# A change to a kernel

A Trainium2 kernel in raw Bass. Each change is traced through the code before it is run; then its result is given, and at the end why.

## The inputs

From the reference program:

~~~python
kernel_name = 'mk_conv_seq_d4_conv_nchw16_r4_045031'
~~~

The reference program's inputs, by name, type and shape:

~~~text
x: float32 [16, 16, 32, 32]
L0_conv_pn_g: float32 [1024]
L0_conv_pn_b: float32 [1024]
L0_conv_Wqk_p: float32 [1024, 2048]
L0_conv_Wv_p: float32 [1024, 1024]
L0_conv_conv_p_w: float32 [128, 1, 3, 3]
L0_conv_conv_p_b: float32 [128]
L0_conv_Wout_p: float32 [1024, 1024]
L0_conv_pln_g: float32 [1024]
L0_conv_pln_b: float32 [1024]
L0_conv_Wqk_w: float32 [1024, 2048]
L0_conv_wn_g: float32 [16384]
L0_conv_wn_b: float32 [16384]
L0_conv_Wv_w: float32 [16384, 1024]
L0_conv_conv_w_w: float32 [128, 1, 3, 3]
L0_conv_conv_w_b: float32 [128]
L0_conv_Wout_w: float32 [1024, 16384]
L1_conv_w1: float32 [16, 16, 3, 3]
L1_conv_b1: float32 [16]
L1_conv_w2: float32 [16, 16, 3, 3]
L1_conv_b2: float32 [16]
L2_conv_w1: float32 [16, 16, 3, 3]
L2_conv_b1: float32 [16]
L2_conv_w2: float32 [16, 16, 3, 3]
L2_conv_b2: float32 [16]
L3_conv_alpha_param: float32 []
L3_conv_beta_param: float32 []
~~~

## The kernel

This version passes the check below. Parts that the changes do not touch are left out, as marked.

~~~python
from contextlib import ExitStack
import concourse.bass as bass
from concourse import mybir
F32 = mybir.dt.float32
FR = mybir.dt.float32r
ALU = mybir.AluOpType
ACT = mybir.ActivationFunctionType
AX = mybir.AxisListType
P = 128
B, C, S = 16, 16, 32
HEADS = 8
PS = 8
PPW = S // PS
TOK = B * PPW * PPW
PD = PS * PS * C
WD = S * S * C
DH = PD // HEADS
KC = PD // P
TT = TOK // P
NBLK = TT * HEADS
BL = B // TT
G = 4
RG = S // G
WP = S + 2
ROWF = WP * B
ROW = S * B
NSLOT = 4
SLOTF = KC * 1024
PREFIX = ["q", "V0", "V1", "k", "V2", "V3", "V4", "v", "V5", "V6", "V7", "wq", "wk", "o"]
NV = WD // P // KC
NO = WD // 1024
V_FIRST = 8
STEPS = 10
NCH = 4
SLOTS = STEPS * NCH
LOOP_FROM = NCH + 3
LOOPS = (SLOTS + 1 - LOOP_FROM) // NCH
LOOP_END = LOOP_FROM + NCH * LOOPS
LN_EPS, D_EPS, DT = 1e-5, 1e-6, 0.01
NCONV = 4
WB = 8
WAVES = S // WB
QUAD = 32
def columns(w, layer):
    return (0 if w == 0 else WB * w - 1 - layer), (S if w == WAVES - 1 else WB * (w + 1) - 1 - layer)
def convs_after(s):
    if s == NO - 1:
        return [(WAVES - 1, layer) for layer in range(NCONV)]
    return [(w, s - G + 1 - G * w) for w in range(WAVES - 1) if 0 <= s - G + 1 - G * w < NCONV]
def halo_rows(eng, copy, shifts, w, layer, source, waits, halo_sem):
    a_, b_ = columns(w, layer)
    src, halo = source
    at = slice(a_ * B, b_ * B)
    cols = lambda part, g0, g1, dw: src[part, g0:g1, a_ + dw:b_ + dw, :].rearrange("p g w b -> p g (w b)")
    for semaphore, count in waits:
        eng.wait_ge(semaphore, count)
    for dw in shifts:
        copy(halo[dw * QUAD:(dw + 1) * QUAD, 1:G, at], cols(slice(P - QUAD, P), 0, G - 1, dw)).then_inc(halo_sem, 1)
    for n, dw in enumerate(shifts):
        eng.wait_ge(halo_sem, (w * NCONV + layer) * 2 * len(shifts) + n + 1)
        copy(halo[dw * QUAD:dw * QUAD + C, 0:G - 1, at], cols(slice(0, C), 1, G, dw)).then_inc(halo_sem, 1)
def pairs_done(w, layer, h):
    return (w * NCONV // 2 + layer // 2) * 2 + h + 1
PARAMS = [("pn_g", KC), ("pn_b", KC), ("pln_g", KC), ("pln_b", KC), ("wn_g", P), ("wn_b", P),
# ... lines 65 to 70 left out
NPARAM = _at
UX = ((1, "SV"), (-1, "-SV"))
UY = ((0, "2DV"), (1, "DV"), (-1, "DV"))
UXY = ((2, "DS"), (1, "2DS"), (-1, "-2DS"), (-2, "-DS"))
UYY = ((0, "6DD"), (1, "4DD"), (-1, "4DD"), (2, "DD"), (-2, "DD"))
UXX = ((0, "-2SS"), (2, "SS"), (-2, "SS"))
MATS = ["SV", "-SV", "DV", "2DV", "SS", "-2SS", "DS", "2DS", "-2DS", "-DS", "DD", "4DD", "6DD", "-2DD"]
PW = S + 4
PROW = PW * B
NVM = 2 * len(MATS) * P
def build(nc, x_patch, x_window, x_conv, params, wqk_p, wv_p, wout_p, wqk_w, wv_w, wout_w,
          conv_band, conv_halo, vmats, edge, y_rows, out):
    with ExitStack() as ctx:
        def sb(name, cols):
            return ctx.enter_context(nc.sbuf_tensor(name, [P, cols], F32))
        def sem(name):
            return ctx.enter_context(nc.semaphore(name))
        with ExitStack() as shared:
            vmr = shared.enter_context(nc.sbuf_tensor("vmr", [P, NVM], FR))
            u_parts = shared.enter_context(nc.sbuf_tensor("u_parts", [P, 2 * NCH * PROW], FR))
        ring = sb("ring", NSLOT * SLOTF)
# ... lines 92 to 102 left out
        small = sb("small", 896)
        bank = ctx.enter_context(nc.psum_tensor("bank", [P, 8, 512], F32))
        def par(name):
            a, b = COL[name]
            return prm[:, a:b]
        ident = par("ident")
        slot = [ring[:, r * SLOTF:(r + 1) * SLOTF].rearrange("p (k n) -> p k n", k=KC) for r in range(NSLOT)]
        fl = reg_a[:, :].rearrange("p (k t) -> p k t", k=KC)
        prob = reg_a[:, :].rearrange("p (i k) -> p i k", i=NBLK)
        sq = reg_b[:, :].rearrange("p (k t) -> p k t", k=KC)
        prob_t = reg_b[:, :].rearrange("p (i q) -> p i q", i=NBLK)
        q_t = reg_c[:, :].rearrange("p (h t) -> p h t", h=HEADS)
        rows = reg_c[:, :].rearrange("p (t e) -> p t e", t=TT)
# ... lines 116 to 121 left out
        xa4 = xa[:, :].rearrange("p (g w b) -> p g w b", g=G, b=B)
        xb4 = reg_d[:, :].rearrange("p (g w b) -> p g w b", g=G, b=B)
        at = [0]
        def sm(cols):
            at[0] += cols
            return small[:, at[0] - cols:at[0]]
# ... lines 128 to 133 left out
        logit, lmax, wexp, wwt, omd, fct, line, ds, nds = (sm(2) for _ in range(9))
# ... lines 135 to 137 left out
        wft = sm(KC * 2 * B)
        ld_patch, ld_prm, ld_win, ld_img = sem("ld_patch"), sem("ld_prm"), sem("ld_win"), sem("ld_img")
        ld_slot = [sem(f"ld_slot{r}") for r in range(NSLOT)]
        ld_band, ld_vm = sem("ld_band"), sem("ld_vm")
        pe = {n: sem("pe_" + n) for n in (
            "slot_used", "patch_mean", "patch_var", "win_mean", "pool", "win_var", "pl_mean", "pl_var", "qkv",
            "scores", "vt", "pt", "attn", "out", "ds", "conv", "fld1", "fld2", "edge")}
        ve = {n: sem("ve_" + n) for n in (
            "order", "consts", "patch_part", "patch_centred", "fl", "win_sums", "win_centred", "win_sq_sums", "xw", "pl_sums",
            "pl_sq_sums", "pln", "negmax", "prob", "pf", "dsl", "stage", "conv", "bank_turn", "img",
            "clip1", "clip2", "slope", "outer", "cross", "kh", "cliph", "diff", "clipd", "u", "pad", "fin", "u0", "halo")}
        ac = {n: sem("ac_" + n) for n in (
            "order", "patch_sq", "patch_std", "fl", "win_sq", "win_std", "pl_std", "qkv", "vt", "exp", "pt", "rows",
            "wwk", "wv", "conv", "evac1", "sqr", "lnw", "psq", "w15", "lnd", "inv", "beta", "x3", "hi", "halo")}
        po = {n: sem("po_" + n) for n in ("zero", "stat", "bandz", "vm", "padz", "lo", "cxy", "m", "absum", "hn", "nk")}
        st_rows, ld_u, st_out = sem("st_rows"), [sem(f"ld_u{x}") for x in range(NCH)], sem("st_out")
        block = ctx.enter_context(nc.Block())
        stat = reg_e
        STATF = KC * B + B
        stat_v = [reg_e[:, 1024 + m * STATF:1024 + (m + 1) * STATF] for m in range(4)]
        CB = (RG + 2) * C
        bands = reg_c[:, 0:3 * NCONV * CB].rearrange("p (m n) -> p m n", n=CB)
        hmats = xw[:, 0:2 * NCONV * P].rearrange("p (m n) -> p m n", n=P)
        halo_of = {0: reg_e[:, :].rearrange("p (g n) -> p g n", g=G), 1: reg_f[:, :].rearrange("p (g n) -> p g n", g=G)}
        def halo_source(layer):
            return (xa4, halo_of[0]) if layer % 2 == 0 else (xb4, halo_of[1])
        def halo_waits(w, layer):
            if layer == 0:
                return [(ve["stage"], G * (w + 1)), (po["zero"], 4)]
            before = ve if layer % 2 == 0 else ac
            return [(before["conv"], pairs_done(w, layer - 1, 1))]
        la = [NVM + 2 * NCH * PROW]
        def arena(cols):
            la[0] += cols
            return ring[:, la[0] - cols:la[0]]
        u = [reg_a[:, x * PROW:(x + 1) * PROW] for x in range(3)] + [reg_g[:, 0:PROW]]
        u3 = lambda c: u[c].rearrange("p (w b) -> p w b", b=B)
        x3 = arena(NCH * ROW).rearrange("p (x n) -> p x n", x=NCH)
        edge_m = arena(P)
        dual = lambda cols: [arena(cols) for _ in range(2)]
        u_hi = [u_parts[:, c * PROW:(c + 1) * PROW] for c in range(NCH)]
        u_lo = [u_parts[:, (NCH + c) * PROW:(NCH + c + 1) * PROW] for c in range(NCH)]
        u_in = lambda c: u3(c)[:, 2:S + 2, :]
        vm = ring[:, la[0]:la[0] + NVM]
        fld = dual(5 * ROW)
        sqs = dual(3 * ROW)
        cxy, mxy, slope = dual(ROW), dual(ROW), dual(ROW)
        ab, abs_ = dual(2 * ROW), dual(ROW)
        num = dual(2 * ROW)
        lnw = [arena(ROW)] * 2
        den, inv = dual(2 * ROW), dual(2 * ROW)
        kh = num
        hb, dif = ([reg_b[:, n * ROW:(n + 1) * ROW] for n in ns] for ns in ((0, 1), (2, 3)))
        assert la[0] <= NSLOT * SLOTF
        def result(x):
            return kh[x // 2][:, (x % 2) * ROW:(x % 2 + 1) * ROW]
        def mat(name, first):
            n = MATS.index(name) + (0 if first else len(MATS))
            return vmr[:, n * P:(n + 1) * P]
        def slot_ready(eng, k):
            eng.wait_ge(ld_slot[k % NSLOT], 16 * (k // NSLOT + 1))
        k0 = len(PREFIX)
        k1 = k0 + NV - V_FIRST
        U_PREFIX = V_FIRST + 2
        U_V = U_PREFIX + NV - V_FIRST
        U_ALL = U_V + NO
        released, n_v = [], 0
        for kind in PREFIX:
# ... lines 206 to 213 left out
        def _(sp):
            sp.dma_start(reg_a[:, :], x_patch).then_inc(ld_patch, 16)
            sp.dma_start(xw[:, 0:P * B], x_window).then_inc(ld_win, 16)
            vslot = 0
            for k, kind in enumerate(PREFIX + ["V"] * NSLOT):
                if k >= NSLOT:
                    sp.wait_ge(*released[k - NSLOT])
                if kind in ("q", "k"):
                    n0 = 0 if kind == "q" else PD
# ... lines 223 to 229 left out
                else:
                    src = wv_w[vslot].rearrange("p (k n) -> p k n", k=KC)
                    vslot += 1
                sp.dma_start(slot[k % NSLOT], src).then_inc(ld_slot[k % NSLOT], 16)
            with sp.Fori(1, (NV - V_FIRST) // NSLOT) as i:
                for m in range(NSLOT):
                    sp.wait_ge(pe["slot_used"], i * NSLOT + (U_PREFIX + m - NSLOT + 1))
                    r = (k0 + m) % NSLOT
                    sp.dma_start(ring[:, r * SLOTF:(r + 1) * SLOTF], wv_w[i * NSLOT + (V_FIRST + m)]).then_inc(ld_slot[r], 16)
            with sp.Fori(0, NO // NSLOT) as i:
                for m in range(NSLOT):
                    sp.wait_ge(pe["slot_used"], i * NSLOT + (U_V + m - NSLOT + 1))
                    r = (k1 + m) % NSLOT
                    sp.dma_start(ring[:, r * SLOTF:(r + 1) * SLOTF], wout_w[i * NSLOT + m]).then_inc(ld_slot[r], 16)
            for part, (w, done) in enumerate(((WAVES - 2, columns(WAVES - 2, NCONV - 1)[1]), (WAVES - 1, S))):
                a_ = 0 if part == 0 else columns(WAVES - 1, NCONV - 1)[0]
                for g in range(G):
                    sp.wait_ge(ve["conv"], pairs_done(w, NCONV - 1, g // 2))
                    sp.dma_start(y_rows[:, g * RG:(g + 1) * RG, a_ * B:done * B].rearrange("c r n -> r c n"),
                                 xa4[:, g, 1 + a_:1 + done, :].rearrange("p w b -> p (w b)")).then_inc(st_rows, 16)
                sp.wait_ge(st_rows, 16 * G * (part + 1))
                if part == 0:
                    sp.wait_ge(po["padz"], 2)
                for x in range(NCH):
                    sp.dma_start(u[x][:, (2 + a_) * B:(2 + done) * B],
                                 y_rows[x * 4:(x + 1) * 4, :, a_ * B:done * B].rearrange("c h n -> (c h) n")).then_inc(ld_u[x], 16)
                if part == 0:
                    sp.wait_ge(pe["slot_used"], U_ALL)
                    sp.dma_start(vm, vmats).then_inc(ld_vm, 16)
                    sp.dma_start(edge_m, edge).then_inc(ld_vm, 16)
            for x in range(NCH):
                sp.wait_ge(ve["fin"], x + 1)
                sp.dma_start(out[x * P:(x + 1) * P, :], result(x)).then_inc(st_out, 16)
            sp.wait_ge(st_out, 16 * NCH)
        @block.tensor
        def _(te):
            def used(ins):
                ins.then_inc(pe["slot_used"], 1)
            def all_sum(dst, src, ready, value, signal):
                te.wait_ge(ready, value)
                te.matmul(dst, ones[:, :], src, start=True, stop=True).then_inc(pe[signal], 1)
            def project_t(k, first, between=None):
                slot_ready(te, k)
                for h in range(HEADS):
# ... lines 274 to 280 left out
                            te.wait_ge(ac["fl"], c + 1)
                        ins = te.matmul(bank[:, 4 + n % 2, (h % 2) * TOK:(h % 2 + 1) * TOK],
                                        slot[k % NSLOT][:, c, h * DH:(h + 1) * DH], fl[:, c, :],
                                        start=(c == 0), stop=(c == KC - 1))
                    if h % 2 == 1:
                        ins.then_inc(pe["qkv"], 1)
            def thin(k, lhs, b_, n0, start, stop):
                for c in range(KC):
                    for j in range(4):
                        ins = te.matmul(bank[32 * j:32 * j + 32, b_, n0:n0 + 256], lhs(c),
                                        slot[k % NSLOT][:, c, 256 * j:256 * j + 256],
                                        start=start and c == 0, stop=stop and c == KC - 1, skip_group_check=True)
                return ins
            def v_slot(s):
                k = PREFIX.index(f"V{s}")
                slot_ready(te, k)
                used(thin(k, lambda c: xw[:, (s * KC + c) * B:(s * KC + c) * B + 2 * B], 7, 0, s == 0, False))
# ... lines 298 to 301 left out
            te.wait_ge(ve["win_sums"], 2)
            te.matmul(bank[:, 3, :], par("pool"), reg_g[:, 0:512], start=True, stop=True).then_inc(pe["pool"], 1)
            all_sum(bank[:, 1, 0:TOK], patch_part2, ve["patch_part"], 2, "patch_var")
            def window_sums():
                te.wait_ge(ve["patch_centred"], 1)
                all_sum(bank[:, 0, 0:B], wsq_sum, ve["win_sq_sums"], 1, "win_var")
                all_sum(bank[:, 1, 0:B], pl_sum, ve["pl_sums"], 1, "pl_mean")
# ... lines 309 to 368 left out
            for n in range(4):
# ... lines 370 to 372 left out
                for c in range(HEADS):
                    ins = te.matmul(bank[:, 4 + n % 2, :], pf_t[:, t * HEADS + c, :],
                                    slot[ko % NSLOT][:, c, half * 512:(half + 1) * 512], start=(c == 0), stop=(c == HEADS - 1))
                ins.then_inc(pe["out"], 1)
            te.wait_ge(ve["dsl"], 2)
            te.matmul(bank[:, 3, 0:64], reg_b[:, 0:P], ident.rearrange("p (g b) -> p g b", g=G)[:, :, 0:B],
                      start=True, stop=True).then_inc(pe["ds"], 1)
            with te.Fori(0, (NV - V_FIRST) // NSLOT) as i:
                for m in range(NSLOT):
                    te.wait_ge(ld_slot[(k0 + m) % NSLOT], i * 16 + 16 * ((k0 + m) // NSLOT + 1))
                    te.wait_ge(po["stat"], i * NSLOT + (m + 1))
                    used(thin(k0 + m, lambda c: stat_v[m][:, c * B:(c + 2) * B], 7, 0, False, False))
            def conv(w, layer):
                a_, b_ = columns(w, layer)
                src, halo = halo_source(layer)
                out_ = lambda g: bank[:, g, 0:(b_ - a_) * B]
                for g in range(G):
                    if layer % 2:
                        te.wait_ge(ac["conv"], pairs_done(w, layer - 1, g // 2))
                    elif layer:
                        te.wait_ge(ve["conv"], pairs_done(w, layer - 1, g // 2))
                    elif w:
                        te.wait_ge(ve["conv"], pairs_done(w - 1, NCONV - 1, g // 2))
                    for dw in range(3):
                        te.matmul(out_(g), bands[:, layer * 3 + dw, C:C + P],
                                  src[:, g, a_ + dw:b_ + dw, :], start=(dw == 0), stop=False)
                te.wait_ge(ac["halo"], 2 * (w * NCONV + layer + 1))
                te.wait_ge(ve["halo"], 4 * (w * NCONV + layer + 1))
                for g in range(G):
                    te.matmul(out_(g), hmats[0:6 * C, layer + (NCONV if g == G - 1 else 0), :], halo[0:6 * C, g, a_ * B:b_ * B],
                              start=False, stop=True).then_inc(pe["conv"], 1)
            for s_ in range(NO):
                i, m = s_ // NSLOT, s_ % NSLOT
                te.wait_ge(ld_slot[(k1 + m) % NSLOT], 16 * i + 16 * ((k1 + m) // NSLOT + 1))
                te.wait_ge(ve["bank_turn"], s_ + 1)
                used(thin(k1 + m, lambda c: wft[:, c * 2 * B:(c + 1) * 2 * B], 4 + m, 0, True, True))
                for w, layer in convs_after(s_):
                    if layer == 0:
                        te.wait_ge(ve["stage"], G * (w + 1))
                    if (w, layer) == (0, 0):
                        te.wait_ge(ld_band, 16 * (RG + 9))
                    conv(w, layer)
            def stencil(dst, c, first, terms, ends):
                last = None
                for part in (u_hi[c], u_lo[c]):
                    p3 = part.rearrange("p (w b) -> p w b", b=B)
                    for n, (off, m) in enumerate(terms):
                        last = te.matmul(dst, mat(m, first), p3[:, 2 + off:2 + off + S, :],
                                         start=(part is u_hi[c] and n == 0),
                                         stop=(part is u_lo[c] and n == len(terms) - 1 and not ends))
                    if ends:
                        last = te.matmul(dst.rearrange("p (w b) -> p w b", b=B)[:, 0:S:S - 1, :], mat(ends, first),
                                         p3[:, 2:S + 2:S - 1, :], start=False, stop=part is u_lo[c])
                return last
            def fields(k, c, first, wait):
                b1 = 5 * (c % 2)
                te.wait_ge(po["lo"], k + 1)
                if wait:
                    te.wait_ge(ac["evac1"], k - 1)
                stencil(bank[:, b1, :], c, first, UX, None)
                stencil(bank[:, b1 + 1, :], c, first, UY, None)
                stencil(bank[:, b1 + 2, :], c, first, UXY, None).then_inc(pe["fld1"], 1)
                if wait or c:
                    te.wait_ge(ve["clip2"], k)
                stencil(bank[:, 3, :], c, first, UYY, "-2DD")
                stencil(bank[:, 4, :], c, first, UXX, None).then_inc(pe["fld2"], 1)
            te.wait_ge(po["vm"], 1)
            te.wait_ge(ld_vm, 32)
            te.wait_ge(ve["conv"], pairs_done(WAVES - 1, NCONV - 1, 1))
            for k in range(4):
                fields(k, k, True, k >= 2)
            with te.Fori(1, STEPS) as i:
                for c in range(NCH):
                    fields(i * NCH + c, c, False, True)
            te.wait_ge(ve["clip2"], SLOTS)
            for x in range(NCH):
                te.wait_ge(ve["pad"], SLOTS - NCH + x + 1)
                te.matmul(bank[:, x, :], edge_m, u_in(x), start=True, stop=True).then_inc(pe["edge"], 1)
        @block.vector
        def _(v):
            n_order = [0]
            def then(ins):
                n_order[0] += 1
                ins.then_inc(ve["order"], 1)
                v.wait_ge(ve["order"], n_order[0])
            def kb(row, k):
                return row.unsqueeze(1).to_broadcast([P, k, row.shape[1]])
# ... lines 460 to 609 left out
            v.tensor_tensor(wft, t1, t2, ALU.add).then_inc(ve["bank_turn"], NSLOT)
            def conv(w, layer):
                a_, b_ = columns(w, layer)
                for h in range(2):
                    v.wait_ge(pe["conv"], (w * NCONV + layer) * G + 2 * h + 2)
                    xv = xa4[:, 2 * h:2 * h + 2, 1 + a_:1 + b_, :]
                    v.scalar_tensor_tensor(
                        xv, bank[:, 2 * h:2 * h + 2, 0:(b_ - a_) * B].rearrange("p g (w b) -> p g w b", b=B),
                        par("conv_b")[:, layer:layer + 1], xv, ALU.add, ALU.add).then_inc(ve["conv"], 1)
# ... lines 619 to 628 left out
                    halo_rows(v, v.tensor_copy, (1, 2), w, layer, halo_source(layer), halo_waits(w, layer), ve["halo"])
                    if layer % 2:
                        conv(w, layer)
            def f(par_, n, m=1):
                return fld[par_][:, n * ROW:(n + m) * ROW]
            def both_ends(c, col, step, apart):
                at = u3(c)[:, col:col + 1, :]
                return bass.AP(at.tensor, at.offset, [at.ap[0], [apart * B, 2], [step * B, 2], [1, B]])
            def slot_step(k, q, c, new, old, end, first=False):
                n = 1 - q
                if new:
                    v.wait_ge(ac["evac1"], k)
                    v.tensor_scalar(f(n, 0, 3), f(n, 0, 3), 10.0, -10.0, ALU.min, ALU.max).then_inc(ve["clip1"], 1)
                if end:
                    v.wait_ge(ac["beta"], k - 2)
                    v.scalar_tensor_tensor(dif[n], kh[n][:, 0:ROW], par("alpha"), hb[n],
                                           ALU.mult, ALU.add).then_inc(ve["diff"], 1)
                if new:
                    v.wait_ge(pe["fld2"], k)
                    v.tensor_scalar(f(n, 3, 2), bank[:, 3:5, :].rearrange("p x n -> p (x n)"), 10.0, -10.0,
                                    ALU.min, ALU.max).then_inc(ve["clip2"], 1)
                if end:
                    v.wait_ge(ve["diff"], k - 2)
                    v.tensor_scalar(dif[n], dif[n], 1.0, -1.0, ALU.min, ALU.max).then_inc(ve["clipd"], 1)
                if new:
                    v.wait_ge(ac["sqr"], k)
                    v.scalar_tensor_tensor(slope[n], sqs[n][:, 0:ROW], 1.0, sqs[n][:, ROW:2 * ROW],
                                           ALU.add, ALU.add).then_inc(ve["slope"], 1)
                if end:
                    v.wait_ge(ve["clipd"], k - 2)
                    if first:
                        v.wait_ge(ac["x3"], k - 2)
                    v.scalar_tensor_tensor(u_in(c), dif[n].rearrange("p (w b) -> p w b", b=B), DT, u_in(c),
                                           ALU.mult, ALU.add).then_inc(ve["u"], 1)
                if old:
                    v.wait_ge(po["nk"], k - 1)
                    v.wait_ge(po["hn"], k - 1)
                    v.wait_ge(ac["inv"], k - 1)
                    v.tensor_tensor(kh[q], num[q], inv[q], ALU.mult).then_inc(ve["kh"], 1)
                if end:
                    v.wait_ge(ve["u"], k - 2)
                    v.tensor_copy(both_ends(c, 0, 2, PW - 3), both_ends(c, 3, 0, S - 3)).then_inc(ve["pad"], 1)
                if new:
                    v.wait_ge(ve["clip2"], k)
                    v.scalar_tensor_tensor(ab[n], sqs[n][:, 0:2 * ROW], 1.0, f(n, 3, 2),
                                           ALU.add, ALU.mult).then_inc(ve["outer"], 1)
                if old:
                    v.wait_ge(ve["kh"], k - 1)
                    v.tensor_scalar(kh[q], kh[q], 5.0, -5.0, ALU.min, ALU.max).then_inc(ve["cliph"], 1)
                if new:
                    v.wait_ge(po["cxy"], k)
                    v.scalar_tensor_tensor(cxy[n], cxy[n], -2.0, f(n, 2), ALU.mult, ALU.mult).then_inc(ve["cross"], 1)
            for n in ("alpha", "beta"):
                then(v.scalar_tensor_tensor(par(n), par(n), -1.0, par(n), ALU.mult, ALU.max))
            for x in range(NCH):
                v.wait_ge(ld_u[x], 32)
                v.tensor_copy(u3(x)[:, 0:PW:PW - 1, :], u3(x)[:, 2:S + 2:S - 1, :]).then_inc(ve["u0"], 1)
            for k in range(1, LOOP_FROM):
                slot_step(k, k % 2, (k - 3) % NCH, True, k > 1, k > 2, True)
            with v.Fori(1, LOOPS + 1) as i:
                for m in range(NCH):
                    slot_step(i * NCH + (m + 3), (m + 3) % 2, m, True, True, True)
            for k in range(LOOP_END, SLOTS + 3):
                slot_step(k, k % 2, (k - 3) % NCH, k <= SLOTS, k <= SLOTS + 1, True)
            for x in range(NCH):
                v.wait_ge(pe["edge"], x + 1)
                v.wait_ge(ac["x3"], x + 1)
                if x == 0:
                    v.wait_ge(ve["diff"], SLOTS)
                v.scalar_tensor_tensor(result(x), bank[:, x, :], 0.7, x3[:, x, :], ALU.mult, ALU.add).then_inc(ve["fin"], 1)
        @block.scalar
        def _(a):
# ... lines 701 to 708 left out
            for c in range(KC):
                a.wait_ge(ve["fl"], c + 1)
                a.activation(fl[:, c, :], fl[:, c, :], ACT.Identity, bias=par("pn_b")[:, c:c + 1]).then_inc(ac["fl"], 1)
            a.wait_ge(ve["win_centred"], 1)
            a.activation(reg_g[:, :], xw[:, 0:P * B], ACT.Square).then_inc(ac["win_sq"], 1)
# ... lines 714 to 726 left out
            for n in range(4):
                a.wait_ge(pe["qkv"], 8 + n + 1)
                a.activation(reg_e[:, n * 512:(n + 1) * 512], bank[:, 4 + n % 2, :], ACT.Copy).then_inc(ac["qkv"], 1)
            for n in range(4):
                a.wait_ge(pe["vt"], n + 1)
                a.activation(reg_f[:, n * 512:(n + 1) * 512], bank[:, 4 + n % 2, :], ACT.Copy).then_inc(ac["vt"], 1)
            a.wait_ge(ve["negmax"], 1)
            for i in range(NBLK):
                a.activation(prob[:, i, :], prob[:, i, :], ACT.Exp, bias=negmax[:, i:i + 1],
                             accum_out=psum_exp[:, i:i + 1]).then_inc(ac["exp"], 1)
            for n in range(4):
                a.wait_ge(pe["pt"], n + 1)
                a.activation(reg_b[:, n * 512:(n + 1) * 512], bank[:, 4 + n % 2, :], ACT.Copy).then_inc(ac["pt"], 1)
            a.wait_ge(pe["slot_used"], U_PREFIX)
            a.activation(reg_b[:, 0:256], bank[:, 6, 256:512], ACT.Copy).then_inc(ac["wwk"], 1)
            a.wait_ge(ve["dsl"], 1)
            a.activation(wexp, logit, ACT.Exp).then_inc(ac["wwk"], 1)
            for n in range(4):
                a.wait_ge(pe["out"], n + 1)
                a.activation(reg_c[:, n * 512:(n + 1) * 512], bank[:, 4 + n % 2, :], ACT.Copy).then_inc(ac["rows"], 1)
            a.wait_ge(pe["slot_used"], U_V)
            a.wait_ge(ve["img"], TT)
            a.activation(reg_b[:, 0:256], bank[:, 7, 0:256], ACT.Copy).then_inc(ac["wv"], 1)
            nc.scalar.preload_act_table_set("natural_log_exp_and_others")
            for w, layer in [c for s_ in range(NO) for c in convs_after(s_)]:
                a_, b_ = columns(w, layer)
                halo_rows(a, lambda o, i: a.activation(o, i, ACT.Copy), (0,), w, layer, halo_source(layer),
                          halo_waits(w, layer), ac["halo"])
                if layer % 2:
                    continue
                for h in range(2):
                    a.wait_ge(pe["conv"], (w * NCONV + layer) * G + 2 * h + 2)
                    a.activation(xb4[:, 2 * h:2 * h + 2, 1 + a_:1 + b_, :],
                                 bank[:, 2 * h:2 * h + 2, 0:(b_ - a_) * B].rearrange("p g (w b) -> p g w b", b=B),
                                 ACT.Relu, bias=par("conv_b")[:, layer:layer + 1]).then_inc(ac["conv"], 1)
            def high(k, c, later):
                if not later:
                    a.wait_ge(ve["u0"], c + 1)
                else:
                    a.wait_ge(ve["pad"], k - (NCH - 1))
                    a.wait_ge(pe["fld2"], k - (NCH - 1))
                a.activation(u_hi[c], u[c], ACT.Copy).then_inc(ac["hi"], 1)
            def evac1(k, n):
                a.wait_ge(pe["fld1"], k)
                a.activation(fld[n][:, 0:3 * ROW], bank[:, 5 * n:5 * n + 3, :].rearrange("p x n -> p (x n)"),
                             ACT.Copy).then_inc(ac["evac1"], 1)
            def slot_step(k, q, new, old, c, ahead):
                n = 1 - q
                if old:
                    a.wait_ge(ac["psq"], k - 1)
                    a.wait_ge(ac["w15"], k - 1)
                    a.activation(den[q], den[q], ACT.Ln, bias=d_eps).then_inc(ac["lnd"], 1)
                if new:
                    a.wait_ge(ve["clip1"], k)
                    a.activation(sqs[n], fld[n][:, 0:3 * ROW], ACT.Square).then_inc(ac["sqr"], 1)
                if old:
                    a.wait_ge(ac["lnd"], k - 1)
                    a.activation(inv[q], den[q], ACT.Exp, scale=-1.0).then_inc(ac["inv"], 1)
                if new:
                    a.wait_ge(ve["slope"], k)
                    a.activation(lnw[n], slope[n], ACT.Ln, bias=d_eps).then_inc(ac["lnw"], 1)
                    a.activation(den[n][:, 0:ROW], slope[n], ACT.Square).then_inc(ac["psq"], 1)
                    a.wait_ge(ac["lnw"], k)
                    a.activation(den[n][:, ROW:2 * ROW], lnw[n], ACT.Exp, bias=ln2, scale=1.5).then_inc(ac["w15"], 1)
                if c is not None:
                    high(k + 1, c, k + 1 >= NCH)
                if ahead:
                    evac1(k + 1, q)
                if old:
                    a.wait_ge(ve["cliph"], k - 1)
                    a.activation(hb[q], kh[q][:, ROW:2 * ROW], ACT.Copy, scale=par("beta")).then_inc(ac["beta"], 1)
            high(0, 0, False)
            high(1, 1, False)
            for x in range(NCH):
                a.wait_ge(ld_u[x], 32)
                a.activation(x3[:, x, :], u_in(x).rearrange("p w b -> p (w b)"), ACT.Copy, scale=0.3).then_inc(ac["x3"], 1)
            evac1(1, 0)
            for k in range(1, LOOP_FROM):
                slot_step(k, k % 2, True, k > 1, (k + 1) % NCH, True)
            with a.Fori(1, LOOPS + 1) as i:
                for m in range(NCH):
# ... lines 808 to 811 left out
        def _(p):
            p.memset(xa[:, :], 0.0).then_inc(po["zero"], 1)
            p.wait_ge(pe["scores"], 4)
            p.memset(reg_d[:, :], 0.0).then_inc(po["zero"], 1)
            p.wait_ge(pe["attn"], 4)
            p.wait_ge(ve["xw"], 1)
            for m in range(NSLOT):
                n = V_FIRST + m
                p.tensor_copy(stat_v[m], xw[:, n * KC * B:n * KC * B + STATF]).then_inc(po["stat"], 1)
            with p.Fori(1, (NV - V_FIRST) // NSLOT) as i:
                for m in range(NSLOT):
                    p.wait_ge(pe["slot_used"], i * NSLOT + (U_PREFIX + m - NSLOT + 1))
                    p.tensor_copy(stat_v[m], xw[:, bass.ds(i * (NSLOT * KC * B) + (V_FIRST + m) * KC * B, STATF)])\
                        .then_inc(po["stat"], 1)
            p.wait_ge(ve["img"], TT)
            p.memset(bands, 0.0).then_inc(po["bandz"], 1)
            p.wait_ge(po["bandz"], 1)
            for r in range(RG):
                p.dma_start(bands[r * C:(r + 1) * C, :, r * C:(r + 3) * C],
                            conv_band.rearrange("c (m n) -> c m n", n=3 * C)).then_inc(ld_band, 16)
            p.wait_ge(pe["slot_used"], U_V)
            p.memset(hmats, 0.0).then_inc(po["bandz"], 1)
            p.wait_ge(po["bandz"], 2)
            halo_src = conv_halo.rearrange("c (s m n) -> c s m n", s=2, n=C)
            for dw in range(3):
                q0, shift = dw * QUAD, slice(dw * C, (dw + 1) * C)
                p.dma_start(hmats[q0 + C:q0 + 2 * C, 0:NCONV, 0:C], halo_src[shift, 0]).then_inc(ld_band, 16)
                p.dma_start(hmats[q0 + C:q0 + 2 * C, NCONV:, 0:C], halo_src[shift, 0]).then_inc(ld_band, 16)
                p.dma_start(hmats[q0:q0 + C, 0:NCONV, P - C:P], halo_src[shift, 1]).then_inc(ld_band, 16)
            p.memset(reg_e[:, :], 0.0).then_inc(po["zero"], 1)
            p.wait_ge(ve["pf"], 4)
            p.memset(reg_f[:, :], 0.0).then_inc(po["zero"], 1)
            p.memset(reg_a[:, :], 0.0).then_inc(po["padz"], 1)
            p.memset(reg_g[:, :], 0.0).then_inc(po["padz"], 1)
            p.wait_ge(ld_vm, 32)
            p.tensor_copy(vmr[:, :], vm).then_inc(po["vm"], 1)
            def low(k, c):
                p.wait_ge(ac["hi"], k + 1)
                p.tensor_tensor(u_lo[c], u[c],
                                u_hi[c].bitcast(F32), ALU.subtract).then_inc(po["lo"], 1)
            def slot_step(k, q, c):
                p.wait_ge(ve["clip1"], k)
                p.tensor_tensor(cxy[q], fld[q][:, 0:ROW], fld[q][:, ROW:2 * ROW], ALU.mult).then_inc(po["cxy"], 1)
                p.wait_ge(ve["clip2"], k)
                p.tensor_tensor(mxy[q], fld[q][:, 3 * ROW:4 * ROW], fld[q][:, 4 * ROW:5 * ROW], ALU.mult).then_inc(po["m"], 1)
                p.wait_ge(po["m"], k)
                p.wait_ge(ac["sqr"], k)
                p.tensor_tensor(num[q][:, 0:ROW], mxy[q], sqs[q][:, 2 * ROW:3 * ROW], ALU.subtract).then_inc(po["nk"], 1)
                p.wait_ge(ve["outer"], k)
                p.tensor_tensor(abs_[q], ab[q][:, 0:ROW], ab[q][:, ROW:2 * ROW], ALU.add).then_inc(po["absum"], 1)
                if c is not None:
                    low(k + 1, c)
                p.wait_ge(ve["cross"], k)
                p.wait_ge(po["absum"], k)
                p.tensor_tensor(num[q][:, ROW:2 * ROW], abs_[q], cxy[q], ALU.add).then_inc(po["hn"], 1)
            low(0, 0)
            low(1, 1)
# ... lines 869 to 876 left out
def vertical_operators(np):
    sv = np.eye(S) * 2 + np.eye(S, k=1) + np.eye(S, k=-1)
    dv = np.eye(S, k=1) - np.eye(S, k=-1)
    edge = np.eye(S)
    edge[0], edge[S - 1] = edge[1], edge[S - 2]
    ops = {"SV": sv / 8, "DV": dv / 8, "SS": sv @ sv / 64, "DS": dv @ sv / 64, "DD": dv @ dv / 64}
    def op(name):
        factor = name[:-2]
        return {"": 1, "-": -1}.get(factor) or int(factor), ops[name[-2:]]
    four = lambda m: np.kron(np.eye(P // S), m.T)
    mats = [four(op(n)[0] * op(n)[1]) for n in MATS] + [four(op(n)[0] * op(n)[1] @ edge) for n in MATS]
    return (np.concatenate(mats, 1).astype(np.float32), four(edge).astype(np.float32))
def kernel(**inputs):
    import numpy as np
    import concourse.bacc as bacc
    from concourse.bass_utils import run_bass_kernel_spmd
    a = {k: np.asarray(v) for k, v in inputs.items()}
    x = a["x"]
    d = {}
    x8 = x.reshape(TT, BL, C, PPW, PS, PPW, PS)
    d["x_patch"] = x8.transpose(4, 6, 2, 0, 5, 3, 1).reshape(P, KC * TOK)
    d["x_window"] = x.transpose(2, 3, 1, 0).reshape(P, P * B)
    d["x_conv"] = x.reshape(B, C, G, RG, S).transpose(3, 1, 2, 4, 0).reshape(P, G * ROW)
    L0 = {k[len("L0_conv_"):]: v for k, v in a.items() if k.startswith("L0_conv_")}
    d["wqk_p"], d["wv_p"], d["wout_p"] = L0["Wqk_p"], L0["Wv_p"], L0["Wout_p"]
    d["wqk_w"] = L0["Wqk_w"].reshape(32, 4, KC, 2, PD).transpose(3, 1, 0, 2, 4).reshape(2, P, SLOTF)
    d["wv_w"] = L0["Wv_w"].reshape(P, NV, SLOTF).transpose(1, 0, 2)
    d["wout_w"] = L0["Wout_w"].reshape(4, KC, 32, G, 4, 2, 4, 8, C).transpose(6, 3, 0, 2, 1, 4, 7, 5, 8)\
        .reshape(NO, P, SLOTF)
    by_quadrant = lambda t: np.broadcast_to(t.reshape(1, 4, 32).transpose(0, 2, 1)[:, :, None, :], (4, 32, 2, 4)).reshape(P, KC)
    conv_w = np.stack([a[f"L{l}_conv_w{i}"] for l in (1, 2) for i in (1, 2)])
    conv_b = np.stack([a[f"L{l}_conv_b{i}"] for l in (1, 2) for i in (1, 2)])
    d["conv_band"] = conv_w[:, :, :, ::-1, :].transpose(2, 0, 4, 3, 1).reshape(C, 3 * NCONV * 3 * C)
    d["conv_halo"] = conv_w[:, :, :, 0::2, :].transpose(4, 2, 3, 0, 1).reshape(3 * C, 2 * NCONV * C)
    tok = np.arange(P)
    rows = tok // 4
    pooled_at = np.arange(P) % 32
    cols = {
        "pn_g": L0["pn_g"].reshape(P, KC), "pn_b": L0["pn_b"].reshape(P, KC),
        "pln_g": L0["pln_g"].reshape(32, 4, KC).transpose(1, 0, 2).reshape(P, KC),
        "pln_b": L0["pln_b"].reshape(32, 4, KC).transpose(1, 0, 2).reshape(P, KC),
        "wn_g": L0["wn_g"].reshape(P, P), "wn_b": L0["wn_b"].reshape(P, P),
        "cp_w": L0["conv_p_w"].reshape(DH, 9), "cp_b": L0["conv_p_b"].reshape(DH, 1),
        "cw_w": by_quadrant(L0["conv_w_w"][:, 0, 1, 1]), "cw_b": by_quadrant(L0["conv_w_b"]),
        "conv_b": np.tile(conv_b.T, (RG, 1)),
        "alpha": np.broadcast_to(a["L3_conv_alpha_param"].reshape(1, 1), (P, 1)),
        "beta": np.broadcast_to(a["L3_conv_beta_param"].reshape(1, 1), (P, 1)),
        "ident": np.eye(P, dtype=np.float32),
        "mask": np.where(tok[:, None] % BL == tok[None] % BL, 0.0, -1e30).astype(np.float32),
        "pool": (((rows // 4)[:, None] * 4 + (tok % 4)[:, None]) == pooled_at[None]).astype(np.float32) / 16,
    }
    d["params"] = np.concatenate([cols[n] for n, _ in PARAMS], 1)
    d["vmats"], d["edge"] = vertical_operators(np)
    nc = bacc.Bacc("TRN2", target_bir_lowering=False, num_devices=1)
    arrays, args = {}, []
    for n in ("x_patch", "x_window", "x_conv", "params", "wqk_p", "wv_p", "wout_p", "wqk_w", "wv_w", "wout_w",
              "conv_band", "conv_halo", "vmats", "edge"):
        arrays[n] = np.ascontiguousarray(d[n])
        assert arrays[n].dtype == np.float32, n
        args.append(nc.dram_tensor(n, arrays[n].shape, F32, kind="ExternalInput").ap())
    args.append(nc.dram_tensor("y_rows", (C, S, ROW), F32, kind="Internal").ap())
    args.append(nc.dram_tensor("out", (NCH * P, ROW), F32, kind="ExternalOutput").ap())
    build(nc, *args)
    r = run_bass_kernel_spmd(nc, [arrays], core_ids=[0])
    return r.results[0]["out"].reshape(C, S, S, B).transpose(3, 0, 1, 2)
~~~

## The check

Each version is built for the chip and then run in the instruction-level simulator with its race detector on. The run must end, and the outputs must be finite and agree with the reference within bounds. A version can fail by a data race, a semaphore race, a deadlock, NaN or inf, wrong values, a read of memory that it has not written, or a refusal by the build. The simulator fills memory that was never written with NaN and refuses most reads of bytes that still belong to an earlier tile. The race detector takes semaphore waits and drains, with what follows from them, as order. Queue order serves between TensorE's matmuls and transposes, except in the row-tile case below; on another engine it does not order a compute instruction's write after an earlier compute instruction's read, whatever the distance. It also counts as data races, when nothing orders them, two engines on one PSUM bank and 32-partition quadrant, reads included; two matmuls from different row tiles of one tiling mode into one bank and quadrant; and two Pool instructions in which different Q7 cores both read or both write the same 16 partitions, the cores being counted from each operand's start partition. A wait on an engine's compute instruction covers its earlier compute instructions. Most reads of SBUF or PSUM bytes last written under another tensor's name are refused, padding included.

## Change 1, to the kernel above

~~~diff
--- before.py
+++ after.py
@@ -32,6 +32,8 @@
 V_FIRST = 8
 STEPS = 10
 NCH = 4
+CC = C // NCH
+HALF = ROW // 2
 SLOTS = STEPS * NCH
 LOOP_FROM = NCH + 3
 LOOPS = (SLOTS + 1 - LOOP_FROM) // NCH
@@ -40,6 +42,7 @@
 NCONV = 4
 WB = 8
 WAVES = S // WB
+NPIECE = 4
 QUAD = 32
 def columns(w, layer):
     return (0 if w == 0 else WB * w - 1 - layer), (S if w == WAVES - 1 else WB * (w + 1) - 1 - layer)
@@ -79,7 +82,7 @@
 PROW = PW * B
 NVM = 2 * len(MATS) * P
 def build(nc, x_patch, x_window, x_conv, params, wqk_p, wv_p, wout_p, wqk_w, wv_w, wout_w,
-          conv_band, conv_halo, vmats, edge, y_rows, out):
+          conv_band, conv_halo, vmats, edge, out):
     with ExitStack() as ctx:
         def sb(name, cols):
             return ctx.enter_context(nc.sbuf_tensor(name, [P, cols], F32))
@@ -106,6 +109,7 @@
             a, b = COL[name]
             return prm[:, a:b]
         ident = par("ident")
+        pick = par("mask")
         slot = [ring[:, r * SLOTF:(r + 1) * SLOTF].rearrange("p (k n) -> p k n", k=KC) for r in range(NSLOT)]
         fl = reg_a[:, :].rearrange("p (k t) -> p k t", k=KC)
         prob = reg_a[:, :].rearrange("p (i k) -> p i k", i=NBLK)
@@ -141,16 +145,16 @@
         ld_band, ld_vm = sem("ld_band"), sem("ld_vm")
         pe = {n: sem("pe_" + n) for n in (
             "slot_used", "patch_mean", "patch_var", "win_mean", "pool", "win_var", "pl_mean", "pl_var", "qkv",
-            "scores", "vt", "pt", "attn", "out", "ds", "conv", "fld1", "fld2", "edge")}
+            "scores", "vt", "pt", "attn", "out", "ds", "conv", "fld1", "fld2", "edge", "chunk")}
         ve = {n: sem("ve_" + n) for n in (
             "order", "consts", "patch_part", "patch_centred", "fl", "win_sums", "win_centred", "win_sq_sums", "xw", "pl_sums",
             "pl_sq_sums", "pln", "negmax", "prob", "pf", "dsl", "stage", "conv", "bank_turn", "img",
-            "clip1", "clip2", "slope", "outer", "cross", "kh", "cliph", "diff", "clipd", "u", "pad", "fin", "u0", "halo")}
+            "clip1", "clip2", "slope", "outer", "cross", "kh", "cliph", "diff", "clipd", "u", "pad", "fin", "u0", "halo", "u_in")}
         ac = {n: sem("ac_" + n) for n in (
             "order", "patch_sq", "patch_std", "fl", "win_sq", "win_std", "pl_std", "qkv", "vt", "exp", "pt", "rows",
-            "wwk", "wv", "conv", "evac1", "sqr", "lnw", "psq", "w15", "lnd", "inv", "beta", "x3", "hi", "halo")}
-        po = {n: sem("po_" + n) for n in ("zero", "stat", "bandz", "vm", "padz", "lo", "cxy", "m", "absum", "hn", "nk")}
-        st_rows, ld_u, st_out = sem("st_rows"), [sem(f"ld_u{x}") for x in range(NCH)], sem("st_out")
+            "wwk", "wv", "conv", "evac1", "sqr", "lnw", "psq", "w15", "lnd", "inv", "beta", "x3", "hi", "halo", "u_in")}
+        po = {n: sem("po_" + n) for n in ("zero", "stat", "bandz", "pick", "vm", "padz", "lo", "cxy", "m", "absum", "hn", "nk")}
+        ld_last, st_out = [sem(f"ld_last{n}") for n in range(NPIECE)], sem("st_out")
         block = ctx.enter_context(nc.Block())
         stat = reg_e
         STATF = KC * B + B
@@ -178,6 +182,7 @@
         u_hi = [u_parts[:, c * PROW:(c + 1) * PROW] for c in range(NCH)]
         u_lo = [u_parts[:, (NCH + c) * PROW:(NCH + c + 1) * PROW] for c in range(NCH)]
         u_in = lambda c: u3(c)[:, 2:S + 2, :]
+        u_half = lambda c, half: u[c][:, 2 * B + half * HALF:2 * B + (half + 1) * HALF]
         vm = ring[:, la[0]:la[0] + NVM]
         fld = dual(5 * ROW)
         sqs = dual(3 * ROW)
@@ -236,27 +241,22 @@
                     sp.wait_ge(pe["slot_used"], i * NSLOT + (U_PREFIX + m - NSLOT + 1))
                     r = (k0 + m) % NSLOT
                     sp.dma_start(ring[:, r * SLOTF:(r + 1) * SLOTF], wv_w[i * NSLOT + (V_FIRST + m)]).then_inc(ld_slot[r], 16)
-            with sp.Fori(0, NO // NSLOT) as i:
+            with sp.Fori(0, NO // NSLOT - 1) as i:
                 for m in range(NSLOT):
                     sp.wait_ge(pe["slot_used"], i * NSLOT + (U_V + m - NSLOT + 1))
                     r = (k1 + m) % NSLOT
                     sp.dma_start(ring[:, r * SLOTF:(r + 1) * SLOTF], wout_w[i * NSLOT + m]).then_inc(ld_slot[r], 16)
-            for part, (w, done) in enumerate(((WAVES - 2, columns(WAVES - 2, NCONV - 1)[1]), (WAVES - 1, S))):
-                a_ = 0 if part == 0 else columns(WAVES - 1, NCONV - 1)[0]
-                for g in range(G):
-                    sp.wait_ge(ve["conv"], pairs_done(w, NCONV - 1, g // 2))
-                    sp.dma_start(y_rows[:, g * RG:(g + 1) * RG, a_ * B:done * B].rearrange("c r n -> r c n"),
-                                 xa4[:, g, 1 + a_:1 + done, :].rearrange("p w b -> p (w b)")).then_inc(st_rows, 16)
-                sp.wait_ge(st_rows, 16 * G * (part + 1))
-                if part == 0:
-                    sp.wait_ge(po["padz"], 2)
-                for x in range(NCH):
-                    sp.dma_start(u[x][:, (2 + a_) * B:(2 + done) * B],
-                                 y_rows[x * 4:(x + 1) * 4, :, a_ * B:done * B].rearrange("c h n -> (c h) n")).then_inc(ld_u[x], 16)
-                if part == 0:
-                    sp.wait_ge(pe["slot_used"], U_ALL)
-                    sp.dma_start(vm, vmats).then_inc(ld_vm, 16)
-                    sp.dma_start(edge_m, edge).then_inc(ld_vm, 16)
+            for s_ in range(NO - NSLOT, NO):
+                sp.wait_ge(pe["slot_used"], U_V + s_ - NSLOT + 1)
+                r = (k1 + s_) % NSLOT
+                if s_ < NO - 1:
+                    sp.dma_start(ring[:, r * SLOTF:(r + 1) * SLOTF], wout_w[s_]).then_inc(ld_slot[r], 16)
+            for n in range(NPIECE):
+                sp.dma_start(ring[:, r * SLOTF + n * SLOTF // NPIECE:r * SLOTF + (n + 1) * SLOTF // NPIECE],
+                             wout_w[NO - 1, :, n * SLOTF // NPIECE:(n + 1) * SLOTF // NPIECE]).then_inc(ld_last[n], 16)
+            sp.wait_ge(pe["slot_used"], U_ALL)
+            sp.dma_start(vm, vmats).then_inc(ld_vm, 16)
+            sp.dma_start(edge_m, edge).then_inc(ld_vm, 16)
             for x in range(NCH):
                 sp.wait_ge(ve["fin"], x + 1)
                 sp.dma_start(out[x * P:(x + 1) * P, :], result(x)).then_inc(st_out, 16)
@@ -284,8 +284,10 @@
                                         start=(c == 0), stop=(c == KC - 1))
                     if h % 2 == 1:
                         ins.then_inc(pe["qkv"], 1)
-            def thin(k, lhs, b_, n0, start, stop):
+            def thin(k, lhs, b_, n0, start, stop, pieces=False):
                 for c in range(KC):
+                    if pieces and c % (KC // NPIECE) == 0:
+                        te.wait_ge(ld_last[c // (KC // NPIECE)], 16)
                     for j in range(4):
                         ins = te.matmul(bank[32 * j:32 * j + 32, b_, n0:n0 + 256], lhs(c),
                                         slot[k % NSLOT][:, c, 256 * j:256 * j + 256],
@@ -401,17 +403,39 @@
                 for g in range(G):
                     te.matmul(out_(g), hmats[0:6 * C, layer + (NCONV if g == G - 1 else 0), :], halo[0:6 * C, g, a_ * B:b_ * B],
                               start=False, stop=True).then_inc(pe["conv"], 1)
+            def chunk_rows(x, g, half):
+                w0 = half * S // 2
+                return te.matmul(bank[QUAD * g:QUAD * (g + 1), 4 + x, (1 - half) * HALF:(2 - half) * HALF],
+                                 pick[:, x * QUAD:(x + 1) * QUAD],
+                                 xa4[:, g, 1 + w0:1 + w0 + S // 2, :], start=True, stop=True, skip_group_check=True)
             for s_ in range(NO):
                 i, m = s_ // NSLOT, s_ % NSLOT
-                te.wait_ge(ld_slot[(k1 + m) % NSLOT], 16 * i + 16 * ((k1 + m) // NSLOT + 1))
+                if s_ < NO - 1:
+                    te.wait_ge(ld_slot[(k1 + m) % NSLOT], 16 * i + 16 * ((k1 + m) // NSLOT + 1))
                 te.wait_ge(ve["bank_turn"], s_ + 1)
-                used(thin(k1 + m, lambda c: wft[:, c * 2 * B:(c + 1) * 2 * B], 4 + m, 0, True, True))
+                used(thin(k1 + m, lambda c: wft[:, c * 2 * B:(c + 1) * 2 * B], 4 + m, 0, True, True, s_ == NO - 1))
+                if s_ == NO - 1:
+                    te.wait_ge(po["pick"], 1)
+                    te.wait_ge(ve["conv"], pairs_done(WAVES - 2, NCONV - 1, 1))
+                    for x in range(NCH):
+                        te.wait_ge(ve["bank_turn"], NO + x + 1)
+                        for g in range(G):
+                            ins = chunk_rows(x, g, 0)
+                        ins.then_inc(pe["chunk"], 1)
                 for w, layer in convs_after(s_):
                     if layer == 0:
                         te.wait_ge(ve["stage"], G * (w + 1))
                     if (w, layer) == (0, 0):
                         te.wait_ge(ld_band, 16 * (RG + 9))
                     conv(w, layer)
+            te.wait_ge(ac["u_in"], NCH)
+            for h in range(2):
+                te.wait_ge(ve["conv"], pairs_done(WAVES - 1, NCONV - 1, h))
+                for x in range(NCH):
+                    for g in (2 * h, 2 * h + 1):
+                        ins = chunk_rows(x, g, 1)
+                    if h:
+                        ins.then_inc(pe["chunk"], 1)
             def stencil(dst, c, first, terms, ends):
                 last = None
                 for part in (u_hi[c], u_lo[c]):
@@ -426,6 +450,9 @@
                 return last
             def fields(k, c, first, wait):
                 b1 = 5 * (c % 2)
+                if first and c == 0:
+                    te.wait_ge(ac["u_in"], NCH + 2)
+                    te.wait_ge(ve["u_in"], 2)
                 te.wait_ge(po["lo"], k + 1)
                 if wait:
                     te.wait_ge(ac["evac1"], k - 1)
@@ -438,7 +465,6 @@
                 stencil(bank[:, 4, :], c, first, UXX, None).then_inc(pe["fld2"], 1)
             te.wait_ge(po["vm"], 1)
             te.wait_ge(ld_vm, 32)
-            te.wait_ge(ve["conv"], pairs_done(WAVES - 1, NCONV - 1, 1))
             for k in range(4):
                 fields(k, k, True, k >= 2)
             with te.Fori(1, STEPS) as i:
@@ -681,7 +707,11 @@
             for n in ("alpha", "beta"):
                 then(v.scalar_tensor_tensor(par(n), par(n), -1.0, par(n), ALU.mult, ALU.max))
             for x in range(NCH):
-                v.wait_ge(ld_u[x], 32)
+                if x % 2 == 0:
+                    v.wait_ge(pe["chunk"], NCH + x + 2)
+                    v.tensor_copy(u_half(x + 1, 1), bank[:, 5 + x, 0:HALF]).then_inc(ve["u_in"], 1)
+                v.wait_ge(ac["u_in"], NCH + x // 2 + 1)
+                v.wait_ge(ve["u_in"], x // 2 + 1)
                 v.tensor_copy(u3(x)[:, 0:PW:PW - 1, :], u3(x)[:, 2:S + 2:S - 1, :]).then_inc(ve["u0"], 1)
             for k in range(1, LOOP_FROM):
                 slot_step(k, k % 2, (k - 3) % NCH, True, k > 1, k > 2, True)
@@ -752,6 +782,11 @@
                 a_, b_ = columns(w, layer)
                 halo_rows(a, lambda o, i: a.activation(o, i, ACT.Copy), (0,), w, layer, halo_source(layer),
                           halo_waits(w, layer), ac["halo"])
+                if (w, layer) == (WAVES - 1, 0):
+                    a.wait_ge(po["padz"], 2)
+                    for x in range(NCH):
+                        a.wait_ge(pe["chunk"], x + 1)
+                        a.activation(u_half(x, 0), bank[:, 4 + x, HALF:2 * HALF], ACT.Copy).then_inc(ac["u_in"], 1)
                 if layer % 2:
                     continue
                 for h in range(2):
@@ -795,10 +830,13 @@
                 if old:
                     a.wait_ge(ve["cliph"], k - 1)
                     a.activation(hb[q], kh[q][:, ROW:2 * ROW], ACT.Copy, scale=par("beta")).then_inc(ac["beta"], 1)
+            for x in (0, 2):
+                a.wait_ge(pe["chunk"], NCH + x + 1)
+                a.activation(u_half(x, 1), bank[:, 4 + x, 0:HALF], ACT.Copy).then_inc(ac["u_in"], 1)
             high(0, 0, False)
             high(1, 1, False)
             for x in range(NCH):
-                a.wait_ge(ld_u[x], 32)
+                a.wait_ge(ve["u0"], x + 1)
                 a.activation(x3[:, x, :], u_in(x).rearrange("p w b -> p (w b)"), ACT.Copy, scale=0.3).then_inc(ac["x3"], 1)
             evac1(1, 0)
             for k in range(1, LOOP_FROM):
@@ -841,6 +879,8 @@
             p.memset(reg_e[:, :], 0.0).then_inc(po["zero"], 1)
             p.wait_ge(ve["pf"], 4)
             p.memset(reg_f[:, :], 0.0).then_inc(po["zero"], 1)
+            p.tensor_copy(pick.rearrange("p (x r c) -> p x r c", x=NCH, c=CC),
+                          ident.rearrange("p (r x c) -> p x r c", x=NCH, c=CC)).then_inc(po["pick"], 1)
             p.memset(reg_a[:, :], 0.0).then_inc(po["padz"], 1)
             p.memset(reg_g[:, :], 0.0).then_inc(po["padz"], 1)
             p.wait_ge(ld_vm, 32)
@@ -883,7 +923,7 @@
     def op(name):
         factor = name[:-2]
         return {"": 1, "-": -1}.get(factor) or int(factor), ops[name[-2:]]
-    four = lambda m: np.kron(np.eye(P // S), m.T)
+    four = lambda m: np.kron(m.T, np.eye(CC))
     mats = [four(op(n)[0] * op(n)[1]) for n in MATS] + [four(op(n)[0] * op(n)[1] @ edge) for n in MATS]
     return (np.concatenate(mats, 1).astype(np.float32), four(edge).astype(np.float32))
 def kernel(**inputs):
@@ -934,8 +974,8 @@
         arrays[n] = np.ascontiguousarray(d[n])
         assert arrays[n].dtype == np.float32, n
         args.append(nc.dram_tensor(n, arrays[n].shape, F32, kind="ExternalInput").ap())
-    args.append(nc.dram_tensor("y_rows", (C, S, ROW), F32, kind="Internal").ap())
     args.append(nc.dram_tensor("out", (NCH * P, ROW), F32, kind="ExternalOutput").ap())
     build(nc, *args)
     r = run_bass_kernel_spmd(nc, [arrays], core_ids=[0])
-    return r.results[0]["out"].reshape(C, S, S, B).transpose(3, 0, 1, 2)
+    y = r.results[0]["out"].reshape(NCH, G, RG, CC, S, B)
+    return y.transpose(5, 0, 3, 1, 2, 4).reshape(B, C, S, S)
~~~

### Trace

1. The diff in order.
   - Constants `CC = 4`, `HALF = 256`, `NPIECE = 4`. The `y_rows` argument goes.
   - `pick` is a new view of the `mask` columns in `prm`.
   - New semaphores: `pe["chunk"]`, `ve["u_in"]`, `ac["u_in"]`, `po["pick"]`, four `ld_last`. Removed: `st_rows`, four `ld_u`.
   - `u_half` views cover reg_a and reg_g.
   - SP: the last slot arrives in four pieces; the DRAM round trip goes; the vm and edge loads follow `U_ALL`.
   - TensorE: `thin` waits per piece, `chunk_rows` writes banks 4 to 7, and `fields` swaps its opening waits.
   - VectorE and ScalarE evacuate chunks into `u`; the `x3` and `u0` waits change.
   - Pool fills `pick`. The host changes the kron order and the output transpose.

2. Last slot on SP. KC = 8, SLOTF = 8192, NO = 16, NV = 16, k1 = 14 + 8 = 22. `Fori(0, 3)` issues s = 0..11 and the Python loop covers 12..15. At s = 15, r = 37 % 4 = 1, and the wait is `U_V + 12`, meaning slots 0..11 are used; s = 11 is the former tenant, 33 % 4 = 1. For s = 15 only the four pieces are issued, into 8192 + n*2048 onward. In `thin`, c = 0, 2, 4, 6 wait for `ld_last[0..3]` at 16, and piece n holds c = 2n and 2n+1. Each piece has its own semaphore, as the Trainium skill's DMA page advises for transfers in flight together. s = 12..14 keep their `ld_slot` counts. Closed.

3. Does `pick` select the right rows? The source column r*16 + x*4 + c goes to x*32 + r*4 + c. `xa4` has partition r*16 + channel, as `x_conv` is laid out by (r, C). The product lands on partition 32g + 4r + c, which is 4h + c for image row h = 8g + r. `np.kron(m.T, np.eye(CC))` is the same order, 32*4 = 128. The output reshape (x, g, r, c, w, b) with transpose (5,0,3,1,2,4) gives b, (x c), (g r), w. Values agree; a one-hot fp32 product adds only zeros.

4. Who still reads the mask when Pool writes `pick`? The line follows `p.wait_ge(ve["pf"], 4)`. The mask belongs to the scores, whose softmax precedes `pf`; its exact line is left out. TensorE reads `pick` only after `te.wait_ge(po["pick"], 1)`. The copy is a 4-D SBUF pattern over 128 partitions, legal on Pool.

5. Early half, at s = 15. TensorE waits `pairs_done(2, 3, 1)`. Wave 2, layer 3 ends at column 8*3-1-3 = 20, so columns 0..15 of `xa4` are final. Wave 3's in-place adds start at 22 (layer 1) and 20 (layer 3), disjoint from columns 0..15. The wave 2 layer 3 convolution is issued at s = 14, so it precedes this wait.

6. Are banks 4+x free? `bank_turn` starts at 4, and the passing wait `s_ + 1` needs the count s+5 after staging s. Bank 4+x was last filled by s = 12+x, hence 17+x = `NO + x + 1`. The largest wait is 20 = 4 + 16. The staging line itself is left out; the count follows if every s increments, as the earlier waits show through s = 11. Nothing printed makes it conditional. `convs_after(15)` also needs stage 16, so VectorE stages slot 15 before its wave 3 work. No cycle there.

7. ScalarE at (3, 0): it does the halo copy first, then waits `padz` 2 and `chunk` x+1, then copies bank 4+x columns 256..511 to `u_half(x, 0)`. TensorE sends all four chunks before conv(3, 0), so the chunk wait needs nothing from ScalarE in return. Pool's `padz` depends on `U_V` and `pf` only. TensorE meanwhile writes other banks. Closed without a deadlock.

8. Late half. TensorE waits `ac["u_in"]` 4 before rewriting banks 4..7, so ScalarE's reads are over. For h = 0 it writes quadrants 0 and 1, for h = 1 quadrants 2 and 3, columns 0..255, from `xa4` 17..32, after `pairs_done(3, 3, h)`. The increment comes on g = 3, so chunk 5..8 marks banks 4..7 whole; the TensorE page of the Trainium skill says matmuls complete in program order. `start=True` clears only bits, per bank and quadrant, and no accumulation is open there. K is 128, so there is a single row tile; the four outputs are column tiles.

9. Do the two readers collide? ScalarE reads bank 4 after 5 and bank 6 after 7. VectorE reads bank 5 after 6 and bank 7 after 8. Each bank has one reader and no later writer until `fields`. There c = 0 waits `ac["u_in"]` 6 and `ve["u_in"]` 2, which ends all reads of banks 4..7 before stencils use 0..4 and 5..7. The removed final `ve["conv"]` wait is now the h = 1 wait in the chunk loop, earlier on the same queue, so banks 0..3 are free.

10. Is `u` complete and ordered? VectorE, x = 0: waits chunk 6, writes u1's late half, then `ac` 5 and `ve` 1 before copying columns 2 and 33 to 0 and 35. x = 1 needs the same counts; x = 2, 3 need 6 and 2. VectorE's write over the Pool memset is ordered through `padz`, ScalarE's `u_in`, TensorE's wait on 4, and `chunk`. `high` waits `u0`, and `x3` waits `u0` x+1, which implies both halves of u[x]. Columns 1 and 34 hold the memset zeros as before.

11. Memory sharing: vmr and u_parts occupy 3584 + 4608 = 8192 columns, the same as one slot, while `x3`, `edge_m` and `vm` lie from 8192 on, inside slot 1. ScalarE's `u_hi` and `x3` come after late chunks, which follow the last `thin` on TensorE. SP's `vm` load waits `U_ALL`, and Pool's vmr copy waits `ld_vm` 32. `fld` overlaps `vm`, but evac1 waits on `fld1`, which TensorE issues after `po["vm"]`. Each name is written under itself before its read.

12. Forecast: no fault emerged. The riskiest new access is TensorE writing banks 4 to 7 beside staging; `te.wait_ge(ve["bank_turn"], NO + x + 1)` closes it, with some doubt because the increment is among the lines left out. The version is expected to pass.

Verdict before the run: it passes the check (chance of passing: 85 in 100).

### Result

The version passed the check.

## Why change 1 passed

A near version failed with a data race:

~~~text
PsumBankConflict: PSUM bank conflict (core 0): PE WRITE(bank) and the earlier DVE READ(bank) both use PSUM bank 7, partitions 0-31, and nothing orders them: the earlier instruction is DVE instruction #195 and engine PE is only synchronized with DVE instructions through #194.
Prior Instruction I-2634 : DVE StreamTranspose wait:S[pe_slot_used]>=34 out=[dt.float32@reg_b_set+1792:[[2048, 128], [1, 256]]] in=[dt.float32@bank_set+3584:[[4096, 128], [1, 256]]]  update:S[ve_bank_turn]++1
[cut]
~~~

From that version to this one:

~~~diff
--- before.py
+++ after.py
@@ -419,4 +419,5 @@
                     te.wait_ge(ve["conv"], pairs_done(WAVES - 2, NCONV - 1, 1))
                     for x in range(NCH):
+                        te.wait_ge(ve["bank_turn"], NO + x + 1)
                         for g in range(G):
                             ins = chunk_rows(x, g, 0)
@@ -428,5 +429,5 @@
                         te.wait_ge(ld_band, 16 * (RG + 9))
                     conv(w, layer)
-            te.wait_ge(ve["stage"], NO)
+            te.wait_ge(ac["u_in"], NCH)
             for h in range(2):
                 te.wait_ge(ve["conv"], pairs_done(WAVES - 1, NCONV - 1, h))
~~~

The riskiest point is the early chunk matmuls after the last `thin`. For x = 3 they write bank 7, columns 256 to 511, one quadrant per g, while VectorE may still be evacuating slot s = 15 from columns 0 to 255 of the same bank. The bytes are disjoint, but the check counts two engines on one bank and 32-partition quadrant, and the Trainium skill's PSUM page says the chip collides there too, at disjoint columns as well.

`te.wait_ge(ve["bank_turn"], NO + x + 1)` keeps it right. The count starts at `NSLOT` = 4 and reaches s + 5 after slot s, so bank 4 + x, last filled by s = 12 + x, is free at 17 + x; for x = 3 that is 20.

The near version lacks this line. The other line that differs guards the late half against ScalarE's reads, which this message does not name. Its message names a StreamTranspose reading `bank_set+3584`, which is 7 * 512, after `pe_slot_used` >= 34 = `U_ALL`, and adding one to `ve_bank_turn`: the evacuation of s = 15. TensorE was synchronized only through #194, one short of #195. The part of the message shown does not print the writer; it is likely the chunk matmul for x = 3, g = 0, since partitions 0-31 are that quadrant. A run on a chip is not run.

The trace in hindsight. The forecast was right. Step 6 decided it: slots 12 + x, counts 17 + x, 20 at the most. It rested on the left-out staging line; the message now shows `S[ve_bank_turn]++1` on the evacuating transpose, and the pass settles that the count is reached.

Step 7 is false at "Pool's `padz` depends on `U_V` and `pf` only": Pool's queue also passes `p.wait_ge(ve["img"], TT)`, waits on `scores`, `attn` and `xw`, and its own `bandz` waits before those memsets. None waits on the chunks, so no deadlock follows. Step 1 is wrong that "`fields` swaps its opening waits": it gains two and loses none, and the removed `ve["conv"]` wait stood before the loop that calls it, as step 9 has it. Step 4 leaned on the left-out line that reads the mask; the pass shows no race there in the simulator.

To carry over. When matmuls reuse PSUM banks that another engine is still evacuating, check that TensorE waits on the last evacuation of each bank, even if the new columns are disjoint, since collisions go by bank and quadrant.
